# Four-layer image network: thresholded attention, gated scan, rank-one attention, bidirectional scan

A Trainium2 kernel in Tile, and a series of changes to it. Each change is traced through the code, then its result is given.

For each image `b` the kernel runs `layer0` (attention with thresholds, then a 3x3 convolution), `layer1` (a gated state-space scan) and `layer2` (attention from rank-one scores), and stores the result in the DRAM tile `x3`. `layer3` then scans all images forward and backward in chunks of `T = 1024` columns, sums both directions in `recon`, and has `finish` apply the group normalisation and residual for each image. TensorE writes matmuls into PSUM banks of 512 fp32 columns, ScalarE evaluates the table functions, and VectorE and GpSimd do the elementwise work, and VectorE the scans. Tiles come from pools in which each tag has a ring of slots. The dependencies recorded between accesses to tiles order the engines, and a slot is reused when all accesses to its earlier tile have finished.

## The inputs

The reference program's inputs, by name, type and shape:

~~~text
x: float32 [4, 128, 64, 64]
L0_conv_q_w: float32 [128, 128]
L0_conv_q_b: float32 [128]
L0_conv_v_w: float32 [128, 128]
L0_conv_v_b: float32 [128]
L0_conv_lw1_w: float32 [32, 128]
L0_conv_lw1_b: float32 [32]
L0_conv_lw2_w: float32 [1, 32]
L0_conv_lw2_b: float32 [1]
L0_conv_bw1_w: float32 [32, 128]
L0_conv_bw1_b: float32 [32]
L0_conv_bw2_w: float32 [1, 32]
L0_conv_bw2_b: float32 [1]
L0_conv_lin_w: float32 [128, 128, 3, 3]
L0_conv_lin_b: float32 [128]
L1_conv_W_in: float32 [128, 256]
L1_conv_K_conv: float32 [128, 1, 3, 3]
L1_conv_b_conv: float32 [128]
L1_conv_gamma: float32 [128]
L1_conv_beta: float32 [128]
L1_conv_W_dt: float32 [128, 136]
L1_conv_b_dt: float32 [136]
L1_conv_W_dtr: float32 [8, 128]
L1_conv_b_dtr: float32 [128]
L1_conv_A_log: float32 [128, 64]
L1_conv_D_param: float32 [128]
L1_conv_W_out: float32 [128, 128]
L2_conv_Wf: float32 [1, 128]
L2_conv_bf: float32 [1]
L2_conv_Wg: float32 [1, 128]
L2_conv_bg: float32 [1]
L2_conv_Wh: float32 [128, 128]
L2_conv_bh: float32 [128]
L3_conv_Win: float32 [512, 128]
L3_conv_conv_w: float32 [256, 1, 4]
L3_conv_conv_b: float32 [256]
L3_conv_Wx: float32 [40, 256]
L3_conv_Wdt: float32 [256, 8]
L3_conv_bdt: float32 [256]
L3_conv_A_log: float32 [256, 16]
L3_conv_D: float32 [256]
L3_conv_Wout: float32 [128, 256]
L3_conv_gn_w: float32 [128]
L3_conv_gn_b: float32 [128]
~~~

## The kernel

This version passes the check below.

~~~python
from contextlib import ExitStack
import concourse.bass as bass
import concourse.tile as tile
from concourse import mybir
from concourse.masks import make_identity
from concourse._compat import with_exitstack
F32 = mybir.dt.float32
AF = mybir.ActivationFunctionType
ALU = mybir.AluOpType
AX = mybir.AxisListType
PSUM = bass.MemoryType.PSUM
DRAM = bass.MemoryType.DRAM
P = 128
IMG = 64
L = IMG * IMG
PADW = IMG + 2
NB = 512
NCH = L // NB
ROWS = NB // IMG
class Net:
    def __init__(self, ctx, tc, ins, out):
        self.tc, self.nc, self.ins, self.out = tc, tc.nc, ins, out
        self.B = ins["x"].shape[0]
        self.const = ctx.enter_context(tc.tile_pool(name="const", bufs=1))
        dram = ctx.enter_context(tc.tile_pool(name="dram", bufs=1, space=DRAM))
        self.x3 = dram.tile([P, self.B * L], F32, name="x3", tag="x3")
        self.shared()
    def pool(self, name, bufs, psum=False):
        if psum:
            return self.tc.tile_pool(name=name, bufs=bufs, space=PSUM)
        return self.tc.tile_pool(name=name, bufs=bufs)
    def load(self, pool, name, src, shape=None):
        t = pool.tile(list(shape or src.shape), F32, name=name, tag=name)
        self.nc.sync.dma_start(out=t, in_=src)
        return t
    def load_all(self, pool, names):
        for n in names:
            setattr(self, n, self.load(pool, n, self.ins[n]))
    def load_rows(self, pool, names):
        for n in names:
            src = self.ins[n]
            width = src.shape[1]
            setattr(self, n, self.load(pool, n, src.to_broadcast([P, width]), [P, width]))
    def replicated(self, pool, name, col):
        k = col.shape[0]
        t = pool.tile([k, P], F32, name=name, tag=name)
        self.nc.vector.tensor_scalar(t, self.ones[0:k, :], col, None, ALU.mult)
        return t
    def row_sum(self, pool, src, n, tag):
        part = pool.tile([P, n // IMG], F32, name=f"{tag}p", tag=f"{tag}p")
        self.nc.vector.tensor_reduce(part, src.rearrange("p (a b) -> p a b", b=IMG), AX.X, ALU.add)
        total = pool.tile([P, 1], F32, name=tag, tag=tag)
        self.nc.vector.tensor_reduce(total, part, AX.X, ALU.add)
        return total
    def softplus(self, pool, out, pre, bias, width):
        nc = self.nc
        v = pool.tile([P, width], F32, name="sp_v", tag="sp_v", bufs=2)
        nc.scalar.activation(v, pre, AF.Identity, bias=bias)
        e = pool.tile([P, width], F32, name="sp_e", tag="sp_e", bufs=2)
        nc.vector.scalar_tensor_tensor(e, v, -1.0, v, ALU.mult, ALU.min)
        nc.scalar.activation(e, e, AF.Exp)
        w = pool.tile([P, width], F32, name="sp_w", tag="sp_w", bufs=2)
        nc.scalar.activation(w, e, AF.Ln, bias=1.0)
        d = pool.tile([P, width], F32, name="sp_d", tag="sp_d", bufs=2)
        nc.vector.tensor_scalar(d, e, 1.0, 1.0, ALU.add, ALU.subtract)
        nc.gpsimd.tensor_tensor(d, e, d, ALU.subtract)
        nc.gpsimd.tensor_tensor(w, w, d, ALU.add)
        nc.vector.scalar_tensor_tensor(out, v, 0.0, w, ALU.max, ALU.add)
    def neg_exp(self, pool, name, a_log, shape):
        a = pool.tile(shape, F32, name=name, tag=name)
        self.nc.scalar.activation(a, a_log, AF.Exp)
        self.nc.vector.tensor_scalar(a, a, -1.0, None, ALU.mult)
        return a
    def diagonals(self, pool, name, cols, n):
        t = pool.tile([P, n, P], F32, name=name, tag=name)
        for i in range(n):
            self.nc.vector.tensor_scalar(t[:, i, :], self.ident, cols[:, i : i + 1], None, ALU.mult)
        return t
    def conv3x3(self, ps, weights, padded, c):
        for kh in range(3):
            for kw in range(3):
                t = kh * 3 + kw
                self.nc.tensor.matmul(
                    ps.rearrange("p (a b) -> p a b", b=IMG),
                    weights[:, t, :],
                    padded[:, c * ROWS + kh : c * ROWS + kh + ROWS, kw : kw + IMG],
                    start=(t == 0),
                    stop=(t == 8),
                )
    def padded_image(self, pool, name):
        t = pool.tile([P, PADW, PADW], F32, name=name, tag=name)
        self.nc.gpsimd.memset(t[:, 0, :], 0.0)
        self.nc.gpsimd.memset(t[:, PADW - 1, :], 0.0)
        self.nc.gpsimd.memset(t[:, 1 : PADW - 1, 0], 0.0)
        self.nc.gpsimd.memset(t[:, 1 : PADW - 1, PADW - 1], 0.0)
        return t
    def shared(self):
        nc, const = self.nc, self.const
        self.ident = const.tile([P, P], F32, name="ident", tag="ident")
        make_identity(nc, self.ident)
        self.ones = const.tile([P, P], F32, name="ones", tag="ones")
        nc.vector.memset(self.ones, 1.0)
        self.mean_c = const.tile([P, P], F32, name="mean_c", tag="mean_c")
        nc.vector.memset(self.mean_c, 1.0 / P)
        self.eps = const.tile([P, 1], F32, name="eps", tag="eps")
        nc.vector.memset(self.eps, 1e-5)
    def weights012(self, pool):
        nc = self.nc
        self.load_all(pool, [
            "q_wT", "q_b", "v_wT", "lw1_wT", "lw1_b", "bw1_wT", "bw1_b", "lw2_wT", "bw2_wT",
            "lin_wT", "lin_b",
            "W_in", "K_conv", "b_conv", "gamma", "beta", "W_dt", "b_dt_r", "b_dt_bc", "W_dtr",
            "b_dtr", "A_log", "D_param", "W_out",
            "WhfT", "WgT",
        ])
        self.load_rows(pool, ["v_b", "lw2_b", "bw2_b", "bf", "bg", "bh"])
        self.lw2_rep = self.replicated(pool, "lw2_rep", self.lw2_wT)
        self.bw2_rep = self.replicated(pool, "bw2_rep", self.bw2_wT)
        self.diag1 = self.diagonals(pool, "diag1", self.K_conv, 9)
        self.A1 = self.neg_exp(pool, "A1", self.A_log, [P, self.A_log.shape[1]])
        self.wg_rep = self.replicated(pool, "wg_rep", self.WgT)
    def layer0(self, b, xpool):
        nc = self.nc
        NT = L // P
        x = xpool.tile([P, L], F32, name=f"x_{b}", tag="x")
        for c in range(NCH):
            s = bass.ts(c, NB)
            nc.sync.dma_start(out=x[:, s], in_=self.ins["x"][b, :, s])
        with self.pool("l0", 1) as big, self.pool("l0t", 2) as tmp, self.pool("l0e", 18) as ep, \
                self.pool("l0p", 1, True) as ps1, self.pool("l0q", 2, True) as ps2:
            q = big.tile([P, L], F32, name="q", tag="q")
            k = big.tile([P, L], F32, name="k", tag="k")
            vT = big.tile([P, NT, P], F32, name="vT", tag="vT")
            ypad = self.padded_image(big, "ypad")
            def misc(name, rows=P):
                return ps2.tile([rows, NB], F32, name=name, tag="misc")
            for c in range(NCH):
                s = bass.ts(c, NB)
                ps = misc("q_ps")
                nc.tensor.matmul(ps, self.q_wT, x[:, s], start=True, stop=True)
                nc.scalar.activation(q[:, s], ps, AF.Identity, bias=self.q_b)
                sq = tmp.tile([P, NB], F32, name="sq", tag="sq")
                nc.gpsimd.tensor_tensor(sq, q[:, s], q[:, s], ALU.mult)
                ss = misc("ss_ps")
                nc.tensor.matmul(ss, self.ones, sq, start=True, stop=True)
                nc.scalar.activation(k[:, s], ss, AF.Sqrt)
                nc.vector.tensor_scalar(k[:, s], k[:, s], 1e-4, None, ALU.max)
                nc.vector.reciprocal(k[:, s], k[:, s])
                nc.gpsimd.tensor_tensor(k[:, s], k[:, s], q[:, s], ALU.mult)
            for g in range(NT // 4):
                ps = misc("v_ps").rearrange("p (a b) -> p a b", b=P)
                for i in range(4):
                    n = 4 * g + i
                    nc.tensor.matmul(ps[:, i, :], x[:, bass.ts(n, P)], self.v_wT, start=True, stop=True)
                nc.vector.tensor_tensor(
                    vT[:, 4 * g : 4 * g + 4, :], ps,
                    self.v_b.unsqueeze(1).to_broadcast([P, 4, P]), ALU.add,
                )
            ksum = self.row_sum(tmp, k, L, "ksum")
            kbar = tmp.tile([P, 1], F32, name="kbar", tag="kbar")
            nc.vector.tensor_scalar(kbar, ksum, 1.0 / L, None, ALU.mult)
            kbar_rep = self.replicated(tmp, "kbar_rep", kbar)
            def hidden(s, wT, bias, name):
                n = wT.shape[1]
                ps = misc(f"{name}_ps", n)
                nc.tensor.matmul(ps, wT, q[:, s], start=True, stop=True)
                z = tmp.tile([n, NB], F32, name=name, tag=name, bufs=1)
                nc.scalar.activation(z, ps, AF.Identity, bias=bias)
                nc.vector.scalar_tensor_tensor(z, z, 0.2, z, ALU.mult, ALU.max)
                return z
            def thresholds(c):
                s = bass.ts(c, NB)
                hw = hidden(s, self.lw1_wT, self.lw1_b, "hw")
                hb = hidden(s, self.bw1_wT, self.bw1_b, "hb")
                ps = misc("mean_ps")
                nc.tensor.matmul(ps, kbar_rep, q[:, s], start=True, stop=True)
                mw = tmp.tile([P, NB], F32, name="mw", tag="mw", bufs=1)
                nc.scalar.copy(mw, ps)
                ps = misc("w_ps")
                nc.tensor.matmul(ps, self.lw2_rep, hw, start=True, stop=True)
                nc.vector.scalar_tensor_tensor(mw, ps, self.lw2_b, mw, ALU.add, ALU.mult)
                ps = misc("b_ps")
                nc.tensor.matmul(ps, self.bw2_rep, hb, start=True, stop=True)
                ncut = tmp.tile([P, NB], F32, name="ncut", tag="ncut")
                nc.vector.scalar_tensor_tensor(ncut, ps, self.bw2_b, mw, ALU.add, ALU.subtract)
                kq = tmp.tile([P, NB], F32, name="kq", tag="sq")
                nc.gpsimd.tensor_tensor(kq, k[:, s], q[:, s], ALU.mult)
                ps = misc("top_ps")
                nc.tensor.matmul(ps, self.ones, kq, start=True, stop=True)
                nmax = tmp.tile([P, NB], F32, name="nmax", tag="nmax")
                nc.vector.tensor_tensor(nmax, ps, ncut, ALU.add)
                nc.vector.tensor_scalar(nmax, nmax, 0.0, -1.0, ALU.max, ALU.mult)
                nc.vector.tensor_tensor(nmax, ps, nmax, ALU.mult)
                return ncut, nmax
            def both(t):
                return t.unsqueeze(1).to_broadcast([P, 2, NB])
            def scores(c, i, ncut, nmax):
                s = bass.ts(c, NB)
                lg = ps2.tile([P, 2, NB], F32, name="lg", tag="lg")
                for j in range(2):
                    nc.tensor.matmul(lg[:, j, :], k[:, bass.ts(2 * i + j, P)], q[:, s], start=True, stop=True)
                t = tmp.tile([P, 2, NB], F32, name="t", tag="t")
                nc.vector.tensor_tensor(t, lg, both(ncut), ALU.add)
                e = ep.tile([P, 2, NB], F32, name="e", tag="e")
                nc.vector.scalar_tensor_tensor(e, t, 0.0, lg, ALU.max, ALU.mult)
                nc.gpsimd.tensor_tensor(e, e, both(nmax), ALU.add)
                nc.scalar.activation(e, e, AF.Exp)
                return t, e
            def summed(i, t, e, zs):
                for j in range(2):
                    nc.tensor.matmul(
                        zs, self.ones, e[:, j, :],
                        start=(i == 0 and j == 0), stop=(i == NT // 2 - 1 and j == 1),
                    )
                nc.vector.scalar_tensor_tensor(e, t, 0.0, e, ALU.is_gt, ALU.mult)
            def weighted(i, e, floor, acc):
                nc.vector.tensor_tensor(e, e, both(floor), ALU.max)
                for j in range(2):
                    nc.tensor.matmul(
                        acc, vT[:, 2 * i + j, :], e[:, j, :],
                        start=(i == 0 and j == 0), stop=(i == NT // 2 - 1 and j == 1),
                    )
            prev = None
            for c in range(NCH + 1):
                if c < NCH:
                    ncut, nmax = thresholds(c)
                    zs = ps1.tile([P, NB], F32, name="zs", tag="zs")
                if prev is not None:
                    acc = ps1.tile([P, NB], F32, name="acc", tag="acc")
                held, tiles = None, []
                for i in range(NT // 2):
                    if c < NCH:
                        now = scores(c, i, ncut, nmax)
                        tiles.append(now[1])
                        if held is not None:
                            summed(i - 1, *held, zs)
                        held = now
                    if prev is not None:
                        weighted(i, prev[0][i], prev[1], acc)
                if prev is not None:
                    nc.vector.tensor_tensor(
                        ypad[:, 1 + (c - 1) * ROWS : 1 + c * ROWS, 1 : 1 + IMG],
                        acc.rearrange("p (a b) -> p a b", b=IMG),
                        prev[2].rearrange("p (a b) -> p a b", b=IMG), ALU.mult,
                    )
                if c < NCH:
                    summed(NT // 2 - 1, *held, zs)
                    floor = tmp.tile([P, NB], F32, name="floor", tag="floor")
                    nc.vector.tensor_scalar(floor, zs, 1e-8, None, ALU.mult)
                    rz = tmp.tile([P, NB], F32, name="rz", tag="rz", bufs=1)
                    nc.vector.reciprocal(rz, zs)
                    prev = (tiles, floor, rz)
            for c in range(NCH):
                s = bass.ts(c, NB)
                ps = misc("conv_ps")
                self.conv3x3(ps, self.lin_wT, ypad, c)
                z = tmp.tile([P, NB], F32, name="z", tag="sq")
                nc.scalar.activation(z, ps, AF.Identity, bias=self.lin_b)
                nc.vector.scalar_tensor_tensor(z, z, 0.2, z, ALU.mult, ALU.max)
                nc.gpsimd.tensor_tensor(x[:, s], x[:, s], z, ALU.add)
        return x
    def layer1(self, x):
        nc = self.nc
        NS = self.A_log.shape[1]
        W = 2048
        with self.pool("l1", 1) as big:
            u = big.tile([P, L], F32, name="u", tag="u")
            y = big.tile([P, L], F32, name="y", tag="y")
            with self.pool("l1b", 1) as mid, self.pool("l1t", 2) as tmp, \
                    self.pool("l1p", 2, True) as ps1, self.pool("l1q", 3, True) as ps3:
                bc = mid.tile([P, L], F32, name="bc", tag="bc")
                delta = mid.tile([P, L], F32, name="delta", tag="delta")
                du = mid.tile([P, L], F32, name="du", tag="du")
                R = self.W_dtr.shape[0]
                def misc(name, rows=P):
                    return ps1.tile([rows, NB], F32, name=name, tag="misc")
                for c in range(NCH):
                    s = bass.ts(c, NB)
                    ps = misc("u0_ps")
                    nc.tensor.matmul(ps, self.W_in[:, 0:P], x[:, s], start=True, stop=True)
                    nc.scalar.copy(u[:, s], ps)
                    ps = misc("mu_ps")
                    nc.tensor.matmul(ps, self.mean_c, u[:, s], start=True, stop=True)
                    nc.vector.tensor_tensor(u[:, s], u[:, s], ps, ALU.subtract)
                    sq = tmp.tile([P, NB], F32, name="sq", tag="sq")
                    nc.gpsimd.tensor_tensor(sq, u[:, s], u[:, s], ALU.mult)
                    ps = misc("var_ps")
                    nc.tensor.matmul(ps, self.mean_c, sq, start=True, stop=True)
                    rs = tmp.tile([P, NB], F32, name="rs", tag="rs")
                    nc.scalar.activation(rs, ps, AF.Sqrt, bias=self.eps)
                    nc.vector.reciprocal(rs, rs)
                    nc.gpsimd.tensor_tensor(u[:, s], u[:, s], rs, ALU.mult)
                    nc.vector.tensor_scalar(u[:, s], u[:, s], self.gamma, self.beta, ALU.mult, ALU.add)
                for c in range(NCH):
                    s = bass.ts(c, NB)
                    ps = misc("bc_ps")
                    nc.tensor.matmul(ps, self.W_dt[:, R : R + 2 * NS], u[:, s], start=True, stop=True)
                    nc.scalar.activation(bc[:, s], ps, AF.Identity, bias=self.b_dt_bc)
                    ps = misc("dt_ps", R)
                    nc.tensor.matmul(ps, self.W_dt[:, 0:R], u[:, s], start=True, stop=True)
                    dt = tmp.tile([R, NB], F32, name="dt", tag="dt")
                    nc.scalar.activation(dt, ps, AF.Identity, bias=self.b_dt_r)
                    ps = misc("de_ps")
                    nc.tensor.matmul(ps, self.W_dtr, dt, start=True, stop=True)
                    self.softplus(tmp, delta[:, s], ps, self.b_dtr, NB)
                    nc.gpsimd.tensor_tensor(du[:, s], delta[:, s], u[:, s], ALU.mult)
                def spread(row, at):
                    ps = ps3.tile([P, 2, NB], F32, name="row", tag="row")
                    for j in range(2):
                        nc.tensor.matmul(
                            ps[:, j, :], self.ident[:, row : row + 1].to_broadcast([P, P]),
                            bc[:, at + j * NB : at + (j + 1) * NB], start=True, stop=True,
                        )
                    return ps.rearrange("p a b -> p (a b)")
                for n in range(NS):
                    last = 0.0
                    for w in range(L // W):
                        at = w * W
                        da = tmp.tile([P, W], F32, name="da", tag="da")
                        nc.scalar.activation(da, delta[:, at : at + W], AF.Exp, scale=self.A1[:, n : n + 1])
                        db = tmp.tile([P, W], F32, name="db", tag="db")
                        for j in range(W // (2 * NB)):
                            o = bass.ts(j, 2 * NB)
                            row = spread(n, at + j * 2 * NB)
                            nc.vector.tensor_tensor(db[:, o], du[:, at + j * 2 * NB : at + (j + 1) * 2 * NB], row, ALU.mult)
                        h = tmp.tile([P, W], F32, name="h", tag="h")
                        nc.vector.tensor_tensor_scan(h, da, db, last, ALU.mult, ALU.add)
                        last = h[:, W - 1 : W]
                        for j in range(W // (2 * NB)):
                            o = bass.ts(j, 2 * NB)
                            row = spread(NS + n, at + j * 2 * NB)
                            to = y[:, at + j * 2 * NB : at + (j + 1) * 2 * NB] if n == 0 else db[:, o]
                            nc.vector.tensor_tensor(to, h[:, o], row, ALU.mult)
                        if n:
                            nc.gpsimd.tensor_tensor(y[:, at : at + W], y[:, at : at + W], db, ALU.add)
            with self.pool("l1c", 1) as mid, self.pool("l1d", 2) as tmp, self.pool("l1r", 4, True) as ps1:
                cpad = self.padded_image(mid, "cpad")
                for c in range(NCH):
                    s = bass.ts(c, NB)
                    ps = ps1.tile([P, NB], F32, name="xc_ps", tag="misc")
                    nc.tensor.matmul(ps, self.W_in[:, P : 2 * P], x[:, s], start=True, stop=True)
                    nc.scalar.copy(
                        cpad[:, 1 + c * ROWS : 1 + (c + 1) * ROWS, 1 : 1 + IMG],
                        ps.rearrange("p (a b) -> p a b", b=IMG),
                    )
                for c in range(NCH):
                    s = bass.ts(c, NB)
                    ps = ps1.tile([P, NB], F32, name="dw_ps", tag="misc")
                    self.conv3x3(ps, self.diag1, cpad, c)
                    sl = tmp.tile([P, NB], F32, name="sl", tag="sl")
                    nc.scalar.activation(sl, ps, AF.Silu, bias=self.b_conv)
                    nc.vector.scalar_tensor_tensor(sl, ps, self.b_conv, sl, ALU.add, ALU.mult)
                    nc.vector.scalar_tensor_tensor(y[:, s], u[:, s], self.D_param, y[:, s], ALU.mult, ALU.add)
                    nc.gpsimd.tensor_tensor(y[:, s], y[:, s], sl, ALU.add)
                    ps = ps1.tile([P, NB], F32, name="o_ps", tag="misc")
                    nc.tensor.matmul(ps, self.W_out, y[:, s], start=True, stop=True)
                    nc.vector.tensor_tensor(x[:, s], x[:, s], ps, ALU.add)
        return x
    def layer2(self, b, x):
        nc = self.nc
        NT = L // P
        with self.pool("l2", 1) as big, self.pool("l2t", 2) as tmp, self.pool("l2e", 3) as ep:
            g = big.tile([P, L], F32, name="g", tag="g")
            hT = big.tile([P, NT, P], F32, name="hT", tag="hT")
            fcol = big.tile([P, NT], F32, name="fcol", tag="fcol")
            ntop = big.tile([P, NT], F32, name="ntop", tag="ntop")
            gx = big.tile([P, 2, NCH], F32, name="gx", tag="gx")
            gm = big.tile([P, 2], F32, name="gm", tag="gm")
            with self.pool("l2p", 4, True) as ps4:
                for c in range(NCH):
                    s = bass.ts(c, NB)
                    ps = ps4.tile([P, NB], F32, name="g_ps", tag="misc")
                    nc.tensor.matmul(ps, self.wg_rep, x[:, s], start=True, stop=True)
                    nc.scalar.activation(g[:, s], ps, AF.Identity, bias=self.bg)
                    nc.vector.tensor_reduce(gx[:, 0, c : c + 1], g[:, s], AX.X, ALU.max)
                    nc.vector.tensor_reduce(gx[:, 1, c : c + 1], g[:, s], AX.X, ALU.min)
                for t in range(NT):
                    ps = ps4.tile([P, NB], F32, name="h_ps", tag="misc")
                    nc.tensor.matmul(ps[:, 0 : P + 1], x[:, bass.ts(t, P)], self.WhfT, start=True, stop=True)
                    nc.vector.tensor_tensor(hT[:, t, :], ps[:, 0:P], self.bh, ALU.add)
                    nc.vector.tensor_tensor(fcol[:, t : t + 1], ps[:, P : P + 1], self.bf, ALU.add)
            nc.vector.tensor_reduce(gm[:, 0:1], gx[:, 0, :], AX.X, ALU.max)
            nc.vector.tensor_reduce(gm[:, 1:2], gx[:, 1, :], AX.X, ALU.min)
            nc.vector.tensor_scalar(ntop, fcol, gm[:, 0:1], None, ALU.mult)
            nc.vector.scalar_tensor_tensor(ntop, fcol, gm[:, 1:2], ntop, ALU.mult, ALU.max)
            nc.vector.tensor_scalar(ntop, ntop, -1.0, None, ALU.mult)
            with self.pool("l2a", 1, True) as ps1:
                accs = [ps1.tile([P, NB], F32, name=f"acc{c}", tag=f"acc{c}") for c in range(NCH)]
                for t in range(NT):
                    e = ep.tile([P, L], F32, name="e", tag="e")
                    z = tmp.tile([P, 1], F32, name="z", tag="z")
                    nc.scalar.activation(
                        e, g, AF.Exp, bias=ntop[:, t : t + 1], scale=fcol[:, t : t + 1], accum_out=z,
                    )
                    nc.vector.reciprocal(z, z)
                    nc.vector.tensor_scalar(hT[:, t, :], hT[:, t, :], z, None, ALU.mult)
                    for c in range(NCH):
                        nc.tensor.matmul(accs[c], hT[:, t, :], e[:, bass.ts(c, NB)], start=(t == 0), stop=(t == NT - 1))
                for c in range(NCH):
                    s = bass.ts(c, NB)
                    o = tmp.tile([P, NB], F32, name="o", tag="o")
                    nc.vector.tensor_tensor(o, accs[c], x[:, s], ALU.add)
                    nc.sync.dma_start(out=self.x3[:, b * L + c * NB : b * L + (c + 1) * NB], in_=o)
    def weights3(self, pool):
        nc = self.nc
        self.load_all(pool, [
            "WinT", "conv_b", "WxT", "WdtT", "bdt", "A_log3", "D3", "WoutT", "gn_w", "gn_b",
        ])
        self.J = self.A_log3.shape[1]
        self.NS3 = self.A_log3.shape[2]
        self.K3 = self.ins["conv_w"].shape[0]
        E = self.J * P
        self.A3 = self.neg_exp(pool, "A3", self.A_log3, [P, self.J, self.NS3])
        self.Wk = pool.tile([P, self.K3, E], F32, name="Wk", tag="Wk")
        for i in range(self.K3):
            nc.sync.dma_start(out=self.Wk[:, i, :], in_=self.ins["conv_w"][i : i + 1, :].to_broadcast([P, E]))
            nc.vector.tensor_tensor(self.Wk[:, i, :], self.Wk[:, i, :], self.WinT[:, 0:E], ALU.mult)
        G = 32
        self.group = pool.tile([P, P], F32, name="group", tag="group")
        nc.vector.memset(self.group, 0.0)
        for g in range(P // G):
            nc.vector.memset(self.group[g * G : (g + 1) * G, g * G : (g + 1) * G], 1.0 / (G * L))
    def scan_chunk(self, pools, recon, carry, ch, forward):
        nc = self.nc
        T, H = self.T, self.K3 - 1
        N = self.B * L
        J, NS = self.J, self.NS3
        E = J * P
        R = self.WdtT.shape[0]
        work, tmp, ps1, ps3 = pools
        lo = ch * T
        xt = work.tile([P, T + H], F32, name="xt", tag="xt")
        first, end = (lo - H, lo + T) if forward else (lo, lo + T + H)
        a, z = max(first, 0), min(end, N)
        if a > first:
            nc.vector.memset(xt[:, 0 : a - first], 0.0)
        if z < end:
            nc.vector.memset(xt[:, z - first : T + H], 0.0)
        nc.sync.dma_start(out=xt[:, a - first : z - first], in_=self.x3[:, a:z])
        own = H if forward else 0
        u = work.tile([P, J, T], F32, name="u", tag="u")
        delta = work.tile([P, J, T], F32, name="delta", tag="delta")
        du = work.tile([P, J, T], F32, name="du", tag="du")
        y = work.tile([P, J, T], F32, name="y", tag="y")
        bc = work.tile([2 * NS, T], F32, name="bc", tag="bc")
        def misc(name, rows=P):
            return ps1.tile([rows, NB], F32, name=name, tag="misc")
        for j in range(J):
            for c in range(T // NB):
                s = bass.ts(c, NB)
                ps = misc("u_ps")
                for i in range(self.K3):
                    o = c * NB + (i if forward else H - i)
                    nc.tensor.matmul(
                        ps, self.Wk[:, i, bass.ts(j, P)], xt[:, o : o + NB],
                        start=(i == 0), stop=(i == self.K3 - 1),
                    )
                nc.scalar.activation(u[:, j, s], ps, AF.Silu, bias=self.conv_b[:, j : j + 1])
        for c in range(T // NB):
            s = bass.ts(c, NB)
            ps = misc("bc_ps", 2 * NS)
            for j in range(J):
                nc.tensor.matmul(ps, self.WxT[:, j, R : R + 2 * NS], u[:, j, s], start=(j == 0), stop=(j == J - 1))
            nc.scalar.copy(bc[:, s], ps)
            ps = misc("dt_ps", R)
            for j in range(J):
                nc.tensor.matmul(ps, self.WxT[:, j, 0:R], u[:, j, s], start=(j == 0), stop=(j == J - 1))
            dt = tmp.tile([R, NB], F32, name="dt", tag="dt", bufs=1)
            nc.scalar.copy(dt, ps)
            for j in range(J):
                ps = misc("de_ps")
                nc.tensor.matmul(ps, self.WdtT[:, bass.ts(j, P)], dt, start=True, stop=True)
                self.softplus(tmp, delta[:, j, s], ps, self.bdt[:, j : j + 1], NB)
                nc.gpsimd.tensor_tensor(du[:, j, s], delta[:, j, s], u[:, j, s], ALU.mult)
        def spread(row):
            ps = ps3.tile([P, T // NB, NB], F32, name="row", tag="row")
            for c in range(T // NB):
                nc.tensor.matmul(
                    ps[:, c, :], self.ident[0 : 2 * NS, row : row + 1].to_broadcast([2 * NS, P]),
                    bc[:, bass.ts(c, NB)], start=True, stop=True,
                )
            return ps.rearrange("p a b -> p (a b)")
        way = slice(None, None, 1 if forward else -1)
        at = T - 1 if forward else 0
        for n in range(NS):
            row_b, row_c = spread(n), spread(NS + n)
            for j in range(J):
                da = tmp.tile([P, T], F32, name="da", tag="da", bufs=2)
                nc.scalar.activation(da, delta[:, j, :], AF.Exp, scale=self.A3[:, j, n : n + 1])
                db = tmp.tile([P, T], F32, name="db", tag="db")
                nc.vector.tensor_tensor(db, du[:, j, :], row_b, ALU.mult)
                h = tmp.tile([P, T], F32, name="h", tag="h", bufs=2)
                nc.vector.tensor_tensor_scan(
                    h[:, way], da[:, way], db[:, way], carry[:, j, n : n + 1], ALU.mult, ALU.add,
                )
                nc.scalar.copy(carry[:, j, n : n + 1], h[:, at : at + 1])
                nc.vector.tensor_tensor(y[:, j, :] if n == 0 else db, h, row_c, ALU.mult)
                if n:
                    nc.gpsimd.tensor_tensor(y[:, j, :], y[:, j, :], db, ALU.add)
        for j in range(J):
            nc.vector.scalar_tensor_tensor(y[:, j, :], u[:, j, :], self.D3[:, j : j + 1], y[:, j, :], ALU.mult, ALU.add)
            for c in range(T // NB):
                s = bass.ts(c, NB)
                o = own + c * NB
                ps = misc("z_ps")
                nc.tensor.matmul(ps, self.WinT[:, E + j * P : E + (j + 1) * P], xt[:, o : o + NB], start=True, stop=True)
                sz = tmp.tile([P, NB], F32, name="sz", tag="sz", bufs=2)
                nc.scalar.activation(sz, ps, AF.Silu)
                nc.gpsimd.tensor_tensor(y[:, j, s], y[:, j, s], sz, ALU.mult)
        for c in range(T // NB):
            s = bass.ts(c, NB)
            r = recon[:, lo + c * NB : lo + (c + 1) * NB]
            ps = misc("o_ps")
            for j in range(J):
                nc.tensor.matmul(ps, self.WoutT[:, j, :], y[:, j, s], start=(j == 0), stop=(j == J - 1))
            if forward:
                nc.scalar.copy(r, ps)
            else:
                nc.vector.tensor_tensor(r, r, ps, ALU.add)
    def finish(self, pools, recon, b):
        nc = self.nc
        _, tmp, ps1, _ = pools
        r = recon[:, bass.ts(b, L)]
        W = 2 * NB
        def over_group(v, name):
            ps = ps1.tile([P, NB], F32, name=f"{name}_ps", tag="misc")
            nc.tensor.matmul(ps[:, 0:1], self.group, v, start=True, stop=True)
            return ps[:, 0:1]
        mean = tmp.tile([P, 1], F32, name="mean", tag="mean")
        nc.vector.tensor_copy(mean, over_group(self.row_sum(tmp, r, L, "rsum"), "mean"))
        nmean = tmp.tile([P, 1], F32, name="nmean", tag="nmean")
        nc.vector.tensor_scalar(nmean, mean, -1.0, None, ALU.mult)
        dev = tmp.tile([P, L // W], F32, name="dev", tag="dev")
        for c in range(L // W):
            sq = tmp.tile([P, W], F32, name="sq", tag="h", bufs=2)
            nc.scalar.activation(sq, r[:, bass.ts(c, W)], AF.Square, bias=nmean, accum_out=dev[:, c : c + 1])
        dsum = tmp.tile([P, 1], F32, name="dsum", tag="dsum")
        nc.vector.tensor_reduce(dsum, dev, AX.X, ALU.add)
        var = over_group(dsum, "var")
        scale = tmp.tile([P, 1], F32, name="scale", tag="scale")
        nc.scalar.activation(scale, var, AF.Sqrt, bias=self.eps)
        nc.vector.reciprocal(scale, scale)
        nc.vector.tensor_tensor(scale, scale, self.gn_w, ALU.mult)
        shift = tmp.tile([P, 1], F32, name="shift", tag="shift")
        nc.vector.scalar_tensor_tensor(shift, nmean, scale, self.gn_b, ALU.mult, ALU.add)
        for c in range(L // W):
            s = bass.ts(c, W)
            res = tmp.tile([P, W], F32, name="res", tag="da", bufs=2)
            nc.sync.dma_start(out=res, in_=self.x3[:, b * L + c * W : b * L + (c + 1) * W])
            o = tmp.tile([P, W], F32, name="o", tag="db")
            nc.scalar.activation(o, r[:, s], AF.Silu, bias=shift, scale=scale)
            nc.gpsimd.tensor_tensor(o, o, res, ALU.add)
            nc.sync.dma_start(out=self.out[b, :, s], in_=o)
    def layer3(self):
        nc = self.nc
        self.T = T = 1024
        N = self.B * L
        with self.pool("l3w", 1) as big, self.pool("l3", 2) as work, self.pool("l3t", 3) as tmp, \
                self.pool("l3p", 2, True) as ps1, self.pool("l3q", 3, True) as ps3:
            self.weights3(big)
            recon = big.tile([P, N], F32, name="recon", tag="recon")
            pools = (work, tmp, ps1, ps3)
            for forward in (True, False):
                carry = big.tile([P, self.J, self.NS3], F32, name=f"carry{int(forward)}", tag=f"carry{int(forward)}")
                nc.vector.memset(carry, 0.0)
                order = range(N // T)
                for ch in order if forward else reversed(order):
                    self.scan_chunk(pools, recon, carry, ch, forward)
                    if not forward and ch % (L // T) == 0:
                        self.finish(pools, recon, ch // (L // T))
@with_exitstack
def conv_seq_kernel(ctx: ExitStack, tc: tile.TileContext, ins, out: bass.AP):
    net = Net(ctx, tc, ins, out)
    with net.pool("w012", 1) as pool, net.pool("x", 1) as xpool:
        net.weights012(pool)
        for b in range(net.B):
            x = net.layer0(b, xpool)
            x = net.layer1(x)
            net.layer2(b, x)
    net.layer3()
def layouts(i):
    import numpy as np
    col = lambda v: v.reshape(-1, 1)
    row = lambda v: v.reshape(1, -1)
    tiles = lambda v: v.reshape(-1, 128, *v.shape[1:]).swapaxes(0, 1)
    B, C = i["x"].shape[:2]
    r = i["L1_conv_W_dtr"].shape[0]
    out = {
        "x": i["x"].reshape(B, C, -1),
        "q_wT": i["L0_conv_q_w"].T,
        "q_b": col(i["L0_conv_q_b"]),
        "v_wT": i["L0_conv_v_w"].T,
        "v_b": row(i["L0_conv_v_b"]),
        "lw1_wT": i["L0_conv_lw1_w"].T,
        "lw1_b": col(i["L0_conv_lw1_b"]),
        "lw2_wT": i["L0_conv_lw2_w"].T,
        "lw2_b": row(i["L0_conv_lw2_b"]),
        "bw1_wT": i["L0_conv_bw1_w"].T,
        "bw1_b": col(i["L0_conv_bw1_b"]),
        "bw2_wT": i["L0_conv_bw2_w"].T,
        "bw2_b": row(i["L0_conv_bw2_b"]),
        "lin_wT": i["L0_conv_lin_w"].transpose(1, 2, 3, 0).reshape(C, 9, C),
        "lin_b": col(i["L0_conv_lin_b"]),
        "W_in": i["L1_conv_W_in"],
        "K_conv": i["L1_conv_K_conv"].reshape(C, 9),
        "b_conv": col(i["L1_conv_b_conv"]),
        "gamma": col(i["L1_conv_gamma"]),
        "beta": col(i["L1_conv_beta"]),
        "W_dt": i["L1_conv_W_dt"],
        "b_dt_r": col(i["L1_conv_b_dt"][:r]),
        "b_dt_bc": col(i["L1_conv_b_dt"][r:]),
        "W_dtr": i["L1_conv_W_dtr"],
        "b_dtr": col(i["L1_conv_b_dtr"]),
        "A_log": i["L1_conv_A_log"],
        "D_param": col(i["L1_conv_D_param"]),
        "W_out": i["L1_conv_W_out"],
        "WgT": i["L2_conv_Wg"].T,
        "WhfT": np.concatenate([i["L2_conv_Wh"].T, i["L2_conv_Wf"].T], axis=1),
        "bf": row(i["L2_conv_bf"]),
        "bg": row(i["L2_conv_bg"]),
        "bh": row(i["L2_conv_bh"]),
        "WinT": i["L3_conv_Win"].T,
        "conv_w": i["L3_conv_conv_w"][:, 0, :].T,
        "conv_b": tiles(i["L3_conv_conv_b"]),
        "WxT": tiles(i["L3_conv_Wx"].T),
        "WdtT": i["L3_conv_Wdt"].T,
        "bdt": tiles(i["L3_conv_bdt"]),
        "A_log3": tiles(i["L3_conv_A_log"]),
        "D3": tiles(i["L3_conv_D"]),
        "WoutT": tiles(i["L3_conv_Wout"].T),
        "gn_w": col(i["L3_conv_gn_w"]),
        "gn_b": col(i["L3_conv_gn_b"]),
    }
    return {k: np.ascontiguousarray(v) for k, v in out.items()}
def kernel(**inputs):
    import numpy as _np
    import concourse.bacc as _bacc
    import concourse.tile as _tile
    from concourse import mybir as _mybir
    from concourse.bass_utils import run_bass_kernel_spmd as _run
    inputs = {k: _np.asarray(v) for k, v in inputs.items()}
    shape = inputs["x"].shape
    nc = _bacc.Bacc("TRN2", target_bir_lowering=False, num_devices=1)
    arrays, aps = {}, {}
    for name, a in layouts(inputs).items():
        arrays[f"in_{name}"] = a
        aps[name] = nc.dram_tensor(f"in_{name}", a.shape, _mybir.dt.from_np(a.dtype), kind="ExternalInput").ap()
    flat = (shape[0], shape[1], shape[2] * shape[3])
    out = nc.dram_tensor("out_dram", flat, _mybir.dt.float32, kind="ExternalOutput").ap()
    with _tile.TileContext(nc) as tc:
        conv_seq_kernel(tc, aps, out)
    r = _run(nc, [arrays], core_ids=[0])
    return r.results[0]["out_dram"].reshape(shape)
~~~

## The check

Each version is built for the chip and then run in the instruction-level simulator with its race detector on. The run must end, and the outputs must be finite and agree with the reference within bounds. A version can fail by a data race (a PSUM bank conflict among them), a semaphore race, a deadlock, NaN or inf, wrong values, a read of memory that it has not written, or a refusal by the build. The simulator fills memory that was never written with NaN and refuses most reads of bytes that still belong to an earlier tile. Tile gives a tile its slot at its first write; tiles of one tag take their slots in the order in which the code first writes them, while other ready work may be reordered; a deadlock over slots is found when the kernel is built.

## Change 1, to the kernel above

~~~diff
--- before.py
+++ after.py
@@ -465,7 +465,7 @@
             ps = misc("dt_ps", R)
             for j in range(J):
                 nc.tensor.matmul(ps, self.WxT[:, j, 0:R], u[:, j, s], start=(j == 0), stop=(j == J - 1))
-            dt = tmp.tile([R, NB], F32, name="dt", tag="dt", bufs=1)
+            dt = tmp.tile([R, NB], F32, name="dt", tag="dt")
             nc.scalar.copy(dt, ps)
             for j in range(J):
                 ps = misc("de_ps")
@@ -485,7 +485,7 @@
         for n in range(NS):
             row_b, row_c = spread(n), spread(NS + n)
             for j in range(J):
-                da = tmp.tile([P, T], F32, name="da", tag="da", bufs=2)
+                da = tmp.tile([P, T], F32, name="da", tag="da")
                 nc.scalar.activation(da, delta[:, j, :], AF.Exp, scale=self.A3[:, j, n : n + 1])
                 db = tmp.tile([P, T], F32, name="db", tag="db")
                 nc.vector.tensor_tensor(db, du[:, j, :], row_b, ALU.mult)
~~~

The change drops `bufs=1` from `dt` and `bufs=2` from `da` in `scan_chunk`, so both tiles take the default slot count of pool `l3t`. Two things are to be checked: whether the pools of `layer3` with the added `dt` and `da` slots fit a partition's SBUF, and whether every tile of tags `dt` and `da` in `l3t`, `res` in `finish` included, agrees on its tag's slot count.

`self.pool("l3t", 3)` gives three slots to a tile that names no `bufs`. A `dt` slot is 512 fp32 values, 2 KiB, and a `da` slot 1,024, 4 KiB; two of the first and one of the second add 8 KiB. The wide tags grow from 50 KiB (`sp_*` 16, `dt` 2, `da` 8, `db` 12, `h` 8, `sz` 4) to 58 KiB. What the neighbours leave depends on `self.J` and `self.B`, which come with the inputs. A tag is as wide as its widest tile, so the pool can be sized only after its last tile call, and the calls are met first.

Tag `dt` has one line in `l3t` and agrees with itself. Tag `da` has two, since `pools` hands the same `tmp` to `finish`. The forward chunks trace `da` first, at three slots. `finish` is first reached in the reverse pass where `ch % (L // T) == 0`, four chunks in. Its `sq` agrees with `h` at two. Later, `res = tmp.tile([P, W], F32, name="res", tag="da", bufs=2)` asks for two slots of a ring that has three, and the build stops there.

Verdict: the build refuses it.

Result: the version was refused by the build.

~~~text
AssertionError: In a pool, same tags must have the same bufs, align_bytes and offset, but bufs 2 != 3 or align_bytes 32 != 32 or offset None != None for da
  line 651, in kernel: conv_seq_kernel(tc, aps, out)
  line 580, in conv_seq_kernel: net.layer3()
  line 570, in layer3: self.finish(pools, recon, ch // (L // T))
  line 548, in finish: res = tmp.tile([P, W], F32, name="res", tag="da", bufs=2)
~~~

## Change 2, to the kernel above

~~~diff
--- before.py
+++ after.py
@@ -532,7 +532,7 @@
         nc.vector.tensor_scalar(nmean, mean, -1.0, None, ALU.mult)
         dev = tmp.tile([P, L // W], F32, name="dev", tag="dev")
         for c in range(L // W):
-            sq = tmp.tile([P, W], F32, name="sq", tag="h", bufs=2)
+            sq = tmp.tile([P, W], F32, name="sq", tag="h")
             nc.scalar.activation(sq, r[:, bass.ts(c, W)], AF.Square, bias=nmean, accum_out=dev[:, c : c + 1])
         dsum = tmp.tile([P, 1], F32, name="dsum", tag="dsum")
         nc.vector.tensor_reduce(dsum, dev, AX.X, ALU.add)
~~~

The change drops `bufs=2` from the tile `sq` in `finish`, which shares tag `h` with the scan output of `scan_chunk`. Two things are to be checked: whether `sq` and `h` ask for one and the same slot count under tag `h`, and whether the slots that tag `h` then takes in `l3t` fit SBUF beside the other pools of `layer3`.

`h = tmp.tile([P, T], F32, name="h", tag="h", bufs=2)` in `scan_chunk` is traced in the first forward chunk and gives tag `h` two slots. `layer3` passes the same `pools` to `finish`, so `tmp` there is also `l3t`, opened by `self.pool("l3t", 3)`. In `finish`, `W = 2 * NB` is 1,024, equal to `T`, so `sq` and `h` have the same bytes. Their counts differ: `sq = tmp.tile([P, W], F32, name="sq", tag="h")` names none and takes the pool's three.

`finish` is called only in the reverse pass, where `ch % (L // T) == 0`; with `L // T` at 4 that first holds in the fourth reverse chunk. All forward chunks have by then traced `h` at two. A tag is one ring of slots in its pool, so the request for three is refused at the `sq` line, in the pass `c = 0`.

As to space, two slots are 8 KiB and three are 12 KiB, and no single size exists for a ring asked for with both. The pool can be sized only after its last tile call, which tracing does not reach.

Verdict: the build refuses it.

Result: the version was refused by the build.

~~~text
AssertionError: In a pool, same tags must have the same bufs, align_bytes and offset, but bufs 3 != 2 or align_bytes 32 != 32 or offset None != None for h
  line 651, in kernel: conv_seq_kernel(tc, aps, out)
  line 580, in conv_seq_kernel: net.layer3()
  line 570, in layer3: self.finish(pools, recon, ch // (L // T))
  line 535, in finish: sq = tmp.tile([P, W], F32, name="sq", tag="h")
~~~

## Change 3, to the kernel above

~~~diff
--- before.py
+++ after.py
@@ -164,7 +164,7 @@
                 n = wT.shape[1]
                 ps = misc(f"{name}_ps", n)
                 nc.tensor.matmul(ps, wT, q[:, s], start=True, stop=True)
-                z = tmp.tile([n, NB], F32, name=name, tag=name, bufs=1)
+                z = tmp.tile([n, NB], F32, name=name, tag=name)
                 nc.scalar.activation(z, ps, AF.Identity, bias=bias)
                 nc.vector.scalar_tensor_tensor(z, z, 0.2, z, ALU.mult, ALU.max)
                 return z
@@ -174,7 +174,7 @@
                 hb = hidden(s, self.bw1_wT, self.bw1_b, "hb")
                 ps = misc("mean_ps")
                 nc.tensor.matmul(ps, kbar_rep, q[:, s], start=True, stop=True)
-                mw = tmp.tile([P, NB], F32, name="mw", tag="mw", bufs=1)
+                mw = tmp.tile([P, NB], F32, name="mw", tag="mw")
                 nc.scalar.copy(mw, ps)
                 ps = misc("w_ps")
                 nc.tensor.matmul(ps, self.lw2_rep, hw, start=True, stop=True)
~~~

The change drops `bufs=1` from the tiles `hw`, `hb` and `mw` in `layer0`, so each takes the default two slots of pool `l0t`. Two things are to be checked: whether the three added slots fit a partition's SBUF beside `w012`, `x`, `l0` and `l0e`, and whether each of the three tags is given one slot count at every call in `l0t`.

The Trainium skill's SBUF page leaves about 208 KiB of a partition. `const` holds three 512-byte matrices, 1.5 KiB. `w012` holds `lin_wT` and `diag1` (4.5 KiB each), `W_in` (1 KiB), and eleven tiles of at least 128 columns (`q_wT`, `v_wT`, `W_dt`, `W_dtr`, `W_out`, `WhfT`, `v_b`, `bh`, `lw2_rep`, `bw2_rep`, `wg_rep`): 15.5 KiB before the narrow ones. `x` is 16 KiB. `l0` has `q`, `k` and `vT` at 16 KiB and `ypad` at 66 x 66 x 4 bytes, 65 KiB together.

In `l0t`, `hw`, `hb` and `mw` now take 4 KiB each, whatever their row count; with `sq`, `ncut`, `nmax` and `floor` at 4, `t` at 8, `rz` at 2, `kbar_rep` at 1 and `ksump` at 0.5 the pool is at least 39.5 KiB. The sum is at least 137.5 KiB, leaving at most 70.5. `l0e`, opened next, wants 18 slots of `[P, 2, NB]`, 72 KiB, so it does not fit.

The tags themselves agree: `hw` and `hb` both come from the single line in `hidden`, and `mw` has one line in `thresholds`. Space for `l0e` is what the build lacks.

Verdict: the build refuses it.

Result: the version was refused by the build.

~~~text
ValueError: Not enough space for pool "l0e" with 72 kb per partition, max_allocated=0 in MemoryType.SB. There was 68.71875 kb per partition left
  Pool allocated at kernel.py:129
  line 651, in kernel: conv_seq_kernel(tc, aps, out)
~~~

## Change 4, to the kernel above

~~~diff
--- before.py
+++ after.py
@@ -143,8 +143,8 @@
                 nc.gpsimd.tensor_tensor(sq, q[:, s], q[:, s], ALU.mult)
                 ss = misc("ss_ps")
                 nc.tensor.matmul(ss, self.ones, sq, start=True, stop=True)
-                nc.scalar.activation(k[:, s], ss, AF.Sqrt)
-                nc.vector.tensor_scalar(k[:, s], k[:, s], 1e-4, None, ALU.max)
+                nc.vector.tensor_scalar(k[:, s], ss, 1e-8, None, ALU.max)
+                nc.scalar.activation(k[:, s], k[:, s], AF.Sqrt)
                 nc.vector.reciprocal(k[:, s], k[:, s])
                 nc.gpsimd.tensor_tensor(k[:, s], k[:, s], q[:, s], ALU.mult)
             for g in range(NT // 4):
@@ -183,10 +183,17 @@
                 nc.tensor.matmul(ps, self.bw2_rep, hb, start=True, stop=True)
                 ncut = tmp.tile([P, NB], F32, name="ncut", tag="ncut")
                 nc.vector.scalar_tensor_tensor(ncut, ps, self.bw2_b, mw, ALU.add, ALU.subtract)
-                kq = tmp.tile([P, NB], F32, name="kq", tag="sq")
-                nc.gpsimd.tensor_tensor(kq, k[:, s], q[:, s], ALU.mult)
+                ps = misc("own_ps").rearrange("p (a b) -> p a b", b=P)
+                for i in range(NB // P):
+                    n = bass.ts(c * (NB // P) + i, P)
+                    nc.tensor.matmul(ps[:, i, :], k[:, n], q[:, n], start=True, stop=True)
+                own = tmp.tile([P, NB], F32, name="own", tag="sq")
+                nc.vector.tensor_tensor(
+                    own.rearrange("p (a b) -> p a b", b=P), ps,
+                    self.ident.unsqueeze(1).to_broadcast([P, NB // P, P]), ALU.mult,
+                )
                 ps = misc("top_ps")
-                nc.tensor.matmul(ps, self.ones, kq, start=True, stop=True)
+                nc.tensor.matmul(ps, self.ones, own, start=True, stop=True)
                 nmax = tmp.tile([P, NB], F32, name="nmax", tag="nmax")
                 nc.vector.tensor_tensor(nmax, ps, ncut, ALU.add)
                 nc.vector.tensor_scalar(nmax, nmax, 0.0, -1.0, ALU.max, ALU.mult)
~~~

The change clamps `ss` before the square root instead of after it, and takes the sum behind `top_ps` from the masked diagonal of `k`-by-`q` blocks in `own_ps`. Two things are to be checked: whether the four `start=True` matmuls leave every block of `own_ps` whole, with each diagonal in its query's column, and whether the clamp at `1e-8` gives `k` the floor that `1e-4` gave.

`own_ps` is a `misc` tile of 512 fp32 columns, one 2 KiB bank. Matmul `i` fills columns `i*128` to `i*128+127` with `k[:, n]` against `q[:, n]`, where `n` starts at column `c*512 + i*128`, inside the same `s`. The Trainium skill's PSUM page says that such a start clears the bank's written bits and leaves its data. Each block gets one matmul and nothing accumulates, so all four stay whole.

Entry (m, j) of block `i` is key m times query j. Multiplying by `self.ident` keeps m = j, so column `i*128 + j` holds only its own query's product, on partition j. `self.ones` sums over partitions and puts that value in every row of `top_ps`, as the channel sum of `kq` did. `own` has `kq`'s shape and tag. `own_ps` reuses the slot of `w_ps`, which the `mw` product frees, and `top_ps` that of `b_ps`, freed by `ncut`.

The clamp now reads `ss`, and the square root follows in place on `k[:, s]`. The root of `1e-8` is `1e-4`, and the root rises with its argument, so small sums meet the same floor within the table's rounding and the reciprocal stays finite.

Verdict: it passes the check.

Result: the version passed the check.

## Change 5, to the kernel above

~~~diff
--- before.py
+++ after.py
@@ -485,11 +485,11 @@
         for n in range(NS):
             row_b, row_c = spread(n), spread(NS + n)
             for j in range(J):
-                da = tmp.tile([P, T], F32, name="da", tag="da", bufs=2)
+                da = tmp.tile([P, T], F32, name="da", tag="da")
                 nc.scalar.activation(da, delta[:, j, :], AF.Exp, scale=self.A3[:, j, n : n + 1])
                 db = tmp.tile([P, T], F32, name="db", tag="db")
                 nc.vector.tensor_tensor(db, du[:, j, :], row_b, ALU.mult)
-                h = tmp.tile([P, T], F32, name="h", tag="h", bufs=2)
+                h = tmp.tile([P, T], F32, name="h", tag="h")
                 nc.vector.tensor_tensor_scan(
                     h[:, way], da[:, way], db[:, way], carry[:, j, n : n + 1], ALU.mult, ALU.add,
                 )
~~~

The change drops `bufs=2` from the tiles `da` and `h` in the scan loop of `scan_chunk`, so both take the default three slots of pool `l3t`. Two things are to be checked: whether `res` and `sq` in `finish` agree with `da` and `h` on the slot counts of the tags they share, and whether the added slots fit SBUF beside the other pools of `layer3`.

Pool `l3t` is opened by `self.pool("l3t", 3)`, and `pools` carries it as `tmp` to both `scan_chunk` and `finish`. The first forward chunk traces `da` and then `h` without `bufs`, so both tags get three slots. `finish` still holds `sq = tmp.tile([P, W], F32, name="sq", tag="h", bufs=2)` and `res = tmp.tile([P, W], F32, name="res", tag="da", bufs=2)`.

`finish` is called in the reverse pass when `ch % (L // T) == 0`, which with `L // T` at 4 is first true in the fourth reverse chunk. Its deviation loop traces `sq` before the output loop traces `res`. So `sq` comes first and asks for two slots of tag `h`, a ring that already has three; the build refuses at that line. `res` against `da` is a second fault of the same kind, three against two, and is not reached.

As to space, one more slot each of 4 KiB would add 8 KiB to `l3t`. A tag is as wide as its widest tile, so the pool can be sized only after its last tile call, and tracing ends at `sq` before that sum is formed.

Verdict: the build refuses it.

Result: the version was refused by the build.

~~~text
AssertionError: In a pool, same tags must have the same bufs, align_bytes and offset, but bufs 2 != 3 or align_bytes 32 != 32 or offset None != None for h
  line 651, in kernel: conv_seq_kernel(tc, aps, out)
  line 580, in conv_seq_kernel: net.layer3()
  line 570, in layer3: self.finish(pools, recon, ch // (L // T))
  line 535, in finish: sq = tmp.tile([P, W], F32, name="sq", tag="h", bufs=2)
~~~
